# A change to a kernel

A Trainium2 kernel in Tile for eight cores. Each change is traced through the code before it is run; then its result is given, and at the end why.

## The inputs

From the reference program:

~~~python
kernel_name = 'mk_conv_attn_hybrid_d2_conv_nchw768_r2_1fb899'
~~~

The reference program's inputs, by name, type and shape, before any split over the cores:

~~~text
x: bfloat16 [8, 384, 32, 32]
L0_conv_conv_w: bfloat16 [384, 412]
L0_conv_conv_b: bfloat16 [384]
L1_attn_Wq: bfloat16 [384, 384]
L1_attn_Wk: bfloat16 [384, 384]
L1_attn_Wv: bfloat16 [384, 384]
L1_attn_Wo: bfloat16 [384, 384]
L1_attn_bo: bfloat16 [384]
L1_ffn_in_weight: bfloat16 [1536, 384]
L1_ffn_in_bias: bfloat16 [1536]
L1_ffn_out_weight: bfloat16 [1536, 384]
~~~

## The kernel

This version passes the check below.

~~~python
from contextlib import ExitStack
from concourse import mybir
import concourse.bass as bass
from concourse.libnrt import (
    PhysicalAddress,
    get_dma_mask_from_physical,
    logical_to_physical_core_id,
)
BF = mybir.dt.bfloat16
F32 = mybir.dt.float32
ALU = mybir.AluOpType
AF = mybir.ActivationFunctionType
AX = mybir.AxisListType
ET = mybir.EngineType
N = 1024
C = 384
NH = 12
HID = 1536
SCALE = 32 ** (-0.5)
QW = 256
SENDS = [(0, 512), (512, 256), (768, 256)]
def input_shard_spec():
    return {"x": (("core_a", "core_b", "hbm"), None, None, None)}
def _ap(view, offset, dims):
    return bass.AP(view.tensor, view.offset + offset, [list(view.ap[0])] + dims)
def kernel(tc, ins, outs):
    nc = tc.nc
    out = outs[0]
    pid = nc.sync.partition_id()
    x = ins["x"].rearrange("o (j p) h w -> (o p) j (h w)", p=128)
    V, S, G, PE, SP = nc.vector, nc.scalar, nc.gpsimd, nc.tensor, nc.sync
    with (
        tc.sbuf_pool(name="const", bufs=1) as cp,
        tc.sbuf_pool(name="acts", bufs=1) as ap_,
        tc.sbuf_pool(name="work", bufs=2) as wp,
        tc.sbuf_pool(name="pT", bufs=8) as pp,
        tc.psum_pool(name="ring", bufs=3) as rp,
        tc.psum_pool(name="acc", bufs=1) as accp,
        ExitStack() as es,
    ):
        def ring(dt=F32, name="ring"):
            return rp.tile([128, 2, 512 if dt == F32 else 1024], dt, name=name, tag="ring")
        tail = [False]
        def bank(tag, dt=F32):
            if tail[0] and tag == "fb":
                return ring(dt, "tb")[:, 0, :]
            return accp.tile([128, 512 if dt == F32 else 1024], dt, name=tag, tag=tag)
        pro = ExitStack()
        scr = pro.enter_context(tc.sbuf_pool(name="scr", bufs=1))
        S.preload_act_table_set("natural_log_exp_and_others")
        xs = scr.tile([128, 3, N], BF, name="xs")
        SP.dma_start(out=xs[:, 0], in_=x[:, 0])
        S.dma_start(out=xs[:, 1], in_=x[:, 1])
        SP.dma_start(out=xs[:, 2], in_=x[:, 2])
        wc_nat = scr.tile([128, 3, C + 28], BF, name="wc_nat")
        SP.dma_start(out=wc_nat[:], in_=ins["L0_conv_conv_w"].rearrange("(m p) c -> p m c", p=128))
        w_nat = {}
        for nm in ("Wq", "Wk", "Wv"):
            w_nat[nm] = scr.tile([128, 3, C], BF, name=f"{nm}_nat")
            SP.dma_start(out=w_nat[nm][:], in_=ins[f"L1_attn_{nm}"].rearrange("(m p) c -> p m c", p=128))
        bias_nat = cp.tile([18, 128], BF, name="bias_nat")
        SP.dma_start(out=bias_nat[0:3], in_=ins["L0_conv_conv_b"].rearrange("(m p) -> m p", p=128))
        SP.dma_start(out=bias_nat[3:6], in_=ins["L1_attn_bo"].rearrange("(m p) -> m p", p=128))
        SP.dma_start(out=bias_nat[6:18], in_=ins["L1_ffn_in_bias"].rearrange("(m p) -> m p", p=128))
        idf = scr.tile([128, 128], F32, name="idf")
        G.memset(idf[:], 0.0)
        G.affine_select(out=idf[:], in_=idf[:], pattern=[[-1, 128]], compare_op=ALU.not_equal,
                        fill=1.0, base=0, channel_multiplier=1)
        ident = cp.tile([128, 128], BF, name="ident")
        G.tensor_copy(out=ident[:], in_=idf[:])
        gind = scr.tile([128, 3, 32], F32, name="gind")
        G.memset(gind[:], 1.0 / 12)
        for j in range(3):
            G.affine_select(out=gind[:, j], in_=gind[:, j], pattern=[[-12, 32]], compare_op=ALU.is_ge,
                            fill=0.0, base=128 * j, channel_multiplier=1)
            G.affine_select(out=gind[:, j], in_=gind[:, j], pattern=[[12, 32]], compare_op=ALU.is_ge,
                            fill=0.0, base=11 - 128 * j, channel_multiplier=-1)
        gindT = scr.tile([32, C], F32, name="gindT")
        G.memset(gindT[:], 1.0)
        G.affine_select(out=gindT[:], in_=gindT[:], pattern=[[1, C]], compare_op=ALU.is_ge,
                        fill=0.0, base=0, channel_multiplier=-12)
        G.affine_select(out=gindT[:], in_=gindT[:], pattern=[[-1, C]], compare_op=ALU.is_ge,
                        fill=0.0, base=11, channel_multiplier=12)
        mean_w = cp.tile([128, 128], BF, name="mean_w")
        G.memset(mean_w[:], 1.0 / C)
        ones_w = cp.tile([128, 128], BF, name="ones_w")
        G.memset(ones_w[:], 1.0)
        mask = cp.tile([128, 32], BF, name="mask")
        maskf = cp.tile([128, 32], F32, name="maskf")
        G.memset(maskf[:], 0.0)
        for q in range(4):
            G.affine_select(out=maskf[:], in_=maskf[:], pattern=[[-1, 32]], compare_op=ALU.not_equal,
                            fill=1.0, base=-32 * q, channel_multiplier=1)
        G.tensor_copy(out=mask[:], in_=maskf[:])
        fpad = scr.tile([128, 3, 38, 38], BF, name="fpad")
        G.memset(fpad[:, :, 0:3, :], 0.0)
        G.memset(fpad[:, :, 35:38, :], 0.0)
        G.memset(fpad[:, :, 3:35, 0:3], 0.0)
        G.memset(fpad[:, :, 3:35, 35:38], 0.0)
        invf = scr.tile([28, 104 + N + 104], BF, name="invf")
        G.memset(invf[:, 0:104], 0.0)
        G.memset(invf[:, 104 + N:], 0.0)
        def transpose_w_pe(src):
            pt = ring(BF, "ptw")
            for m in range(3):
                for j in range(3):
                    col = (j % 2) * C + m * 128
                    PE.transpose(pt[:, j // 2, col:col + 128], src[:, m, j * 128:(j + 1) * 128], ident[:])
            return pt
        def ptw_a(dst, pt, cpy):
            cpy(out=dst[:, 0:2, :], in_=pt[:, 0, 0:2 * C].rearrange("p (j c) -> p j c", j=2))
        def ptw_b(dst, pt, cpy):
            cpy(out=dst[:, 2, :], in_=pt[:, 1, 0:C])
        def row_sums(w, m, rs):
            junk = wp.tile([128, C], BF, name="junk", tag="junk")
            S.activation(out=junk[:], in_=w[:, m, :], func=AF.Copy, scale=-1.0 / C, accum_out=rs[:, m:m + 1])
        ms = es.enter_context(tc.manual_schedule(engines={ET.PE, ET.Activation, ET.DVE}))
        st = wp.tile([128, 3, 2, 6], F32, name="st")
        mv = wp.tile([128, 3, 2], F32, name="mv")
        for j in (0, 2):
            for hh in range(2):
                V.bn_stats(out=st[:, j, hh, :], in_=xs[:, j, hh * 512:(hh + 1) * 512])
            V.bn_aggr(out=mv[:, j, :], in_=st[:, j].rearrange("p a b -> p (a b)"))
        junkx = scr.tile([128, N], BF, name="junkx")
        junky = scr.tile([128, N], BF, name="junky")
        S.activation(out=junkx[:], in_=xs[:, 1], func=AF.Square, scale=1.0 / 32, accum_out=mv[:, 1, 1:2])
        S.activation(out=junky[:], in_=xs[:, 1], func=AF.Copy, scale=1.0 / 1024, accum_out=mv[:, 1, 0:1])
        sq = wp.tile([128, 2], F32, name="sq")
        m02 = mv[:, 0:3:2, :]
        V.tensor_mul(out=sq[:], in0=m02[:, :, 0], in1=m02[:, :, 0])
        V.tensor_add(out=m02[:, :, 1], in0=m02[:, :, 1], in1=sq[:])
        wcT = scr.tile([128, 3, C], BF, name="wcT")
        ptw = transpose_w_pe(wc_nat)
        pg = bank("fb")
        for j in (1, 0, 2):
            PE.matmul(pg[0:32, 0:2], lhsT=gind[:, j, :], rhs=mv[:, j, :], start=(j == 1), stop=(j == 2))
        rsum = {}
        for nm in ("Wq", "Wk", "Wv"):
            rsum[nm] = cp.tile([128, 3], F32, name=f"rs{nm}")
        def center_w(nm):
            for m in range(3):
                G.tensor_scalar(out=w_nat[nm][:, m, :], in0=w_nat[nm][:, m, :], scalar1=rsum[nm][:, m:m + 1], scalar2=1.0,
                                op0=ALU.add, op1=ALU.mult)
        gs = wp.tile([32, 4], F32, name="gs")
        V.tensor_copy(out=gs[:, 0:2], in_=pg[0:32, 0:2])
        V.tensor_mul(out=gs[:, 2:3], in0=gs[:, 0:1], in1=gs[:, 0:1])
        V.scalar_tensor_tensor(out=gs[:, 2:3], in0=gs[:, 1:2], scalar=1e-5, in1=gs[:, 2:3], op0=ALU.add, op1=ALU.subtract)
        ptw_b(wcT, ptw, V.tensor_copy)
        for m in range(3):
            row_sums(w_nat["Wq"], m, rsum["Wq"])
        S.activation(out=gs[:, 3:4], in_=gs[:, 2:3], func=AF.Ln)
        ab = wp.tile([32, 2], F32, name="ab")
        S.activation(out=ab[:, 0:1], in_=gs[:, 3:4], func=AF.Exp, scale=-0.5)
        V.scalar_tensor_tensor(out=ab[:, 1:2], in0=gs[:, 0:1], scalar=-1.0, in1=ab[:, 0:1], op0=ALU.mult, op1=ALU.mult)
        for m in range(3):
            row_sums(w_nat["Wk"], m, rsum["Wk"])
        ptw_a(wcT, ptw, V.tensor_copy)
        center_w("Wq")
        ptq = transpose_w_pe(w_nat["Wq"])
        wT = {nm: cp.tile([128, 3, C], BF, name=f"{nm}T") for nm in ("Wq", "Wk", "Wv")}
        center_w("Wk")
        pg2 = bank("pvden")
        for j in range(3):
            PE.matmul(pg2[:, 2 * j:2 * j + 2], lhsT=gindT[:, j * 128:(j + 1) * 128], rhs=ab[:], start=True, stop=True)
        abc = wp.tile([128, 3, 2], F32, name="abc")
        V.tensor_copy(out=abc[:], in_=pg2[:, 0:6].rearrange("p (j t) -> p j t", t=2))
        biasT = cp.tile([128, 18], F32, name="biasT")
        pb = bank("fb", BF)
        PE.transpose(pb[:, 0:18], bias_nat[:], ident[0:18, 0:18])
        wccT = scr.tile([28, C], BF, name="wccT")
        pb2 = bank("pvden", BF)
        for m in range(3):
            PE.transpose(pb2[0:28, m * 128:(m + 1) * 128], wc_nat[:, m, C:C + 28], ident[:])
        S.copy(out=biasT[:], in_=pb[:, 0:18])
        S.copy(out=wccT[:], in_=pb2[0:28, 0:C])
        f2 = scr.tile([128, 3, N], BF, name="f2")
        fin = fpad[:, :, 3:35, 3:35]
        for j in range(3):
            V.tensor_scalar(out=fin[:, j], in0=xs[:, j].rearrange("p (r c) -> p r c", c=32), scalar1=abc[:, j, 0:1],
                            scalar2=abc[:, j, 1:2], op0=ALU.mult, op1=ALU.add)
        for j in range(2):
            S.activation(out=f2[:, j], in_=xs[:, j], func=AF.Square, scale=abc[:, j, 0:1], bias=abc[:, j, 1:2])
        for m in range(3):
            junkv = wp.tile([128, C], BF, name="junkv", tag="junkv")
            V.tensor_scalar(out=junkv[:], in0=w_nat["Wv"][:, m, :], scalar1=-1.0 / C, scalar2=None, op0=ALU.mult, op1=ALU.add,
                            accum_out=rsum["Wv"][:, m:m + 1])
        center_w("Wv")
        V.tensor_mul(out=f2[:, 2].rearrange("p (r c) -> p r c", c=32), in0=fin[:, 2], in1=fin[:, 2])
        gsb = scr.tile([128, 8, 266], BF, name="gsb")
        dg = scr.tile([128, 8, 28, 32], BF, name="dg")
        t16 = scr.tile([128, 8, 28, 16], BF, name="t16")
        t8 = scr.tile([128, 8, 28, 8], BF, name="t8")
        t4 = scr.tile([128, 8, 28, 4], BF, name="t4")
        mk = mask[:]
        def gram(bb):
            pgm = ring(F32, "pgm")
            b0 = 2 * bb
            for b2 in range(2):
                for j in range(3):
                    for q in range(4):
                        r = 4 * (b0 + b2) + q
                        PE.matmul(pgm[32 * q:32 * q + 32, b2, 0:266], lhsT=fpad[:, j, 3 + r, 3:35],
                                  rhs=fpad[:, j, r:r + 7, :].rearrange("p a b -> p (a b)"),
                                  start=(j == 0), stop=(j == 2), tile_position=(0, 32 * q))
            S.copy(out=gsb[:, b0:b0 + 2, :], in_=pgm[:, :, 0:266])
        def pick(E, bb):
            b0 = 2 * bb
            gv = gsb[:, b0:b0 + 2]
            for fam, (off, step) in enumerate(((0, 39), (3, 38), (6, 37), (3 * 38, 1))):
                E.tensor_mul(out=dg[:, b0:b0 + 2, fam * 7:(fam + 1) * 7, :],
                             in0=_ap(gv, off, [[266, 2], [step, 7], [1, 32]]),
                             in1=_ap(mk, 0, [[0, 2], [0, 7], [1, 32]]))
        def tree(E, bb):
            b0 = 2 * bb
            E.tensor_add(out=t16[:, b0:b0 + 2], in0=dg[:, b0:b0 + 2, :, 0:16], in1=dg[:, b0:b0 + 2, :, 16:32])
            E.tensor_add(out=t8[:, b0:b0 + 2], in0=t16[:, b0:b0 + 2, :, 0:8], in1=t16[:, b0:b0 + 2, :, 8:16])
            E.tensor_add(out=t4[:, b0:b0 + 2], in0=t8[:, b0:b0 + 2, :, 0:4], in1=t8[:, b0:b0 + 2, :, 4:8])
        gram(0)
        gram(1)
        ptw_a(wT["Wq"], ptq, S.copy)
        ptw_b(wT["Wq"], ptq, S.copy)
        pn = ring(F32, "pn")
        for hh in range(2):
            for j in range(3):
                PE.matmul(pn[0:28, hh, :], lhsT=ones_w[:, 0:28], rhs=f2[:, j, hh * 512:(hh + 1) * 512], start=(j == 0), stop=(j == 2))
        gram(2)
        gram(3)
        lnt = scr.tile([28, N], F32, name="lnt")
        pick(G, 3)
        pick(V, 0)
        tree(V, 0)
        V.tensor_scalar_max(out=lnt[:], in0=pn[0:28].rearrange("p a b -> p (a b)"), scalar1=1e-24)
        pick(V, 1)
        tree(V, 1)
        pick(V, 2)
        tree(V, 2)
        S.activation(out=lnt[:], in_=lnt[:], func=AF.Ln)
        S.activation(out=invf[:, 104:104 + N], in_=lnt[:], func=AF.Exp, scale=-0.5)
        invs = scr.tile([28, N], BF, name="invs")
        iv = invf[0:1, :]
        for fam, (off, step) in enumerate(((-99, 33), (-96, 32), (-93, 31), (-3, 1))):
            SP.dma_start(out=invs[7 * fam:7 * fam + 7, :],
                         in_=bass.AP(iv.tensor, iv.offset + 104 + off, [list(iv.ap[0]), [step, 7], [1, N]]))
        wo_nat = cp.tile([128, 3, C], BF, name="Wo_nat")
        SP.dma_start(out=wo_nat[:], in_=ins["L1_attn_Wo"].rearrange("(m p) c -> p m c", p=128))
        win_nat = cp.tile([128, 12, C], BF, name="win_nat")
        SP.dma_start(out=win_nat[:], in_=ins["L1_ffn_in_weight"].rearrange("(m p) c -> p m c", p=128))
        wout = cp.tile([128, 12, C], BF, name="wout")
        SP.dma_start(out=wout[:], in_=ins["L1_ffn_out_weight"].rearrange("(m p) c -> p m c", p=128))
        t = ap_.tile([128, 3, N], BF, name="t")
        for nm in ("Wk", "Wv"):
            ptq = transpose_w_pe(w_nat[nm])
            ptw_a(wT[nm], ptq, S.copy)
            ptw_b(wT[nm], ptq, S.copy)
        pcA, pcB, pcC = ring(F32, "pcA"), ring(F32, "pcB"), ring(F32, "pcC")
        pcD = bank("fb")
        pcv = {(0, 0): pcA[:, 0, :], (1, 0): pcA[:, 1, :], (0, 1): pcB[:, 0, :], (1, 1): pcB[:, 1, :],
               (2, 0): pcC[:, 0, :], (2, 1): pcD[:]}
        def conv_f(m, hh):
            for j in range(3):
                PE.matmul(pcv[m, hh], lhsT=wcT[:, j, m * 128:(m + 1) * 128],
                          rhs=fpad[:, j, 3 + 16 * hh:19 + 16 * hh, 3:35], start=(j == 0), stop=False)
            if m == 2:
                PE.matmul(pcv[m, hh], lhsT=ident[:], rhs=xs[:, m, hh * 512:(hh + 1) * 512], start=False, stop=False)
        for m, hh in ((0, 0), (1, 0), (2, 0), (0, 1), (1, 1), (2, 1)):
            conv_f(m, hh)
        V.tensor_mul(out=invs[:], in0=invs[:], in1=invf[:, 104:104 + N])
        tree(V, 3)
        corrT = scr.tile([28, N], BF, name="corrT")
        tsq = scr.tile([128, 3, N], BF, name="tsq")
        for hh in range(2):
            pc = bank("pvden")
            hs = slice(hh * 512, (hh + 1) * 512)
            for b in range(4 * hh, 4 * hh + 4):
                for q in range(4):
                    PE.matmul(pc[0:28, (b % 4) * 128:(b % 4 + 1) * 128], lhsT=t4[:, b, :, q], rhs=ident[:],
                              start=(q == 0), stop=(q == 3))
            V.tensor_mul(out=corrT[:, hs], in0=pc[0:28, :], in1=invs[:, hs])
            for m in (2, 0, 1):
                PE.matmul(pcv[m, hh], lhsT=wccT[:, m * 128:(m + 1) * 128], rhs=corrT[:, hs], start=False, stop=True)
            S.activation(out=t[:, 2, hs], in_=pcv[2, hh], func=AF.Identity, bias=biasT[:, 2:3])
            for m in (0, 1):
                V.scalar_tensor_tensor(out=t[:, m, hs], in0=pcv[m, hh], scalar=biasT[:, m:m + 1],
                                       in1=xs[:, m, hs], op0=ALU.add, op1=ALU.add)
            V.tensor_mul(out=tsq[:, 2, hs], in0=t[:, 2, hs], in1=t[:, 2, hs])
            for m in (0, 1):
                S.activation(out=tsq[:, m, hs], in_=t[:, m, hs], func=AF.Square)
        def ln_stats(pm, p2, src, srcsq):
            for j in range(3):
                PE.matmul(pm, lhsT=mean_w[:], rhs=src(j), start=(j == 0), stop=(j == 2))
            for j in range(3):
                PE.matmul(p2, lhsT=mean_w[:], rhs=srcsq(j), start=(j == 0), stop=(j == 2))
        def ln_var(pm, p2, w, mu_sq):
            mu = wp.tile([128, w], F32, name="ln_mu", tag=f"ln_mu{w}")
            mu_sq(mu[:], pm)
            V.scalar_tensor_tensor(out=mu[:], in0=p2, scalar=1e-5, in1=mu[:], op0=ALU.add, op1=ALU.subtract)
            V.tensor_scalar_max(out=mu[:], in0=mu[:], scalar1=1e-5)
            return mu
        def ln_rstd(dst, mu):
            S.activation(out=mu[:], in_=mu[:], func=AF.Ln)
            S.activation(out=dst, in_=mu[:], func=AF.Exp, scale=-0.5)
        def sq_act(o, i):
            S.activation(out=o, in_=i, func=AF.Square)
        def sq_dve(o, i):
            V.tensor_copy(out=o, in_=i)
            G.tensor_mul(out=o, in0=o, in1=o)
        rstd = ap_.tile([128, N], BF, name="rstd")
        qT = ap_.tile([128, 3, N], BF, name="qT")
        kT = ap_.tile([128, 3, N], BF, name="kT")
        vv = ap_.tile([128, 8, C], BF, name="vv")
        rT = wp.tile([128, 8], F32, name="rT")
        def proj_qk(dst, nm, m, hh, ps):
            hs = slice(hh * 512, (hh + 1) * 512)
            for j in range(3):
                PE.matmul(ps, lhsT=wT[nm][:, j, m * 128:(m + 1) * 128], rhs=t[:, j, hs], start=(j == 0), stop=(j == 2))
            V.tensor_mul(out=dst[:, m, hs], in0=ps, in1=rstd[:, hs])
        def mm_v(b, ps):
            for j in range(3):
                PE.matmul(ps, lhsT=t[:, j, b * 128:(b + 1) * 128], rhs=wT["Wv"][:, j, :], start=(j == 0), stop=(j == 2))
        def ev_v(b, ps, E):
            if E is S:
                S.activation(out=vv[:, b, :], in_=ps, func=AF.Copy, scale=rT[:, b:b + 1])
            else:
                V.tensor_scalar(out=vv[:, b, :], in0=ps, scalar1=rT[:, b:b + 1], scalar2=None, op0=ALU.mult)
        def rstd_cols(hh, pr):
            for b in range(4 * hh, 4 * hh + 4):
                PE.matmul(pr[:, b:b + 1], lhsT=rstd[0:1, b * 128:(b + 1) * 128], rhs=ones_w[0:1, 0:1], start=True, stop=True)
            V.tensor_copy(out=rT[:, 4 * hh:4 * hh + 4], in_=pr[:, 4 * hh:4 * hh + 4])
        h0, h1 = slice(0, 512), slice(512, 1024)
        pms = ring(F32, "pms")
        ln_stats(pms[:, 0, :], pms[:, 1, :], lambda j: t[:, j, h0], lambda j: tsq[:, j, h0])
        pm_, p2_ = bank("pvden"), bank("fb")
        ps = ring(F32, "pqk")
        for nm, o in (("Wk", ps[:, 0, :]), ("Wq", ps[:, 1, :])):
            for j in range(3):
                PE.matmul(o, lhsT=wT[nm][:, j, 0:128], rhs=t[:, j, h0], start=(j == 0), stop=(j == 2))
        mu0 = ln_var(pms[:, 0, :], pms[:, 1, :], 512, sq_act)
        ln_stats(pm_[:], p2_[:], lambda j: t[:, j, h1], lambda j: tsq[:, j, h1])
        ln_rstd(rstd[:, h0], mu0)
        V.tensor_mul(out=kT[:, 0, h0], in0=ps[:, 0, :], in1=rstd[:, h0])
        V.tensor_mul(out=qT[:, 0, h0], in0=ps[:, 1, :], in1=rstd[:, h0])
        o_sb = ap_.tile([128, 3, N], BF, name="o_sb")
        t2 = ap_.tile([128, 3, N], BF, name="t2")
        n2 = ap_.tile([128, 3, N], BF, name="n2")
        winT = cp.tile([128, 3, HID], BF, name="winT")
        WoT = cp.tile([128, 3, C], BF, name="WoT")
        def scores(c, g, kp):
            units = []
            for hp in range(2):
                units.append(ring(F32, "s"))
            for k2 in range(2):
                kb = 2 * kp + k2
                for h in range(4):
                    PE.matmul(units[h // 2][:, h % 2, k2 * QW:(k2 + 1) * QW],
                              lhsT=kT[32 * h:32 * h + 32, g, kb * 128:(kb + 1) * 128],
                              rhs=qT[32 * h:32 * h + 32, g, c * QW:(c + 1) * QW], start=True, stop=True,
                              tile_position=(32 * h, 0))
            return units
        def exps(units):
            pts = []
            for u in units:
                pt = pp.tile([128, 2, 2, QW], BF, name="pt", tag="pt")
                S.activation(out=pt[:].rearrange("p h k q -> p h (k q)"), in_=u[:], func=AF.Exp, scale=SCALE)
                pts.append(pt)
            return pts
        def pvden(acc, g, kp, pts):
            for k2 in range(2):
                kb = 2 * kp + k2
                for h in range(4):
                    PE.matmul(acc[32 * h:32 * h + 32, 0:QW], lhsT=vv[:, kb, (4 * g + h) * 32:(4 * g + h + 1) * 32],
                              rhs=pts[h // 2][:, h % 2, k2, :], start=(kb == 0), stop=False, tile_position=(0, 32 * h))
                for h in range(4):
                    PE.matmul(acc[32 * h:32 * h + 32, QW:2 * QW], lhsT=ones_w[:, 0:32],
                              rhs=pts[h // 2][:, h % 2, k2, :], start=False, stop=(kb == 7), tile_position=(0, 32 * h))
        def normalise(acc, c, g, last):
            if last:
                rec = wp.tile([128, QW], F32, name="rec", tag="rec")
                S.activation(out=rec[:], in_=acc[:, QW:2 * QW], func=AF.Ln)
                S.activation(out=rec[:], in_=rec[:], func=AF.Exp, scale=-1.0)
                V.tensor_mul(out=o_sb[:, g, c * QW:(c + 1) * QW], in0=acc[:, 0:QW], in1=rec[:])
                return
            pd = wp.tile([128, 2 * QW], F32, name="pd", tag="pd")
            V.tensor_copy(out=pd[:], in_=acc[:])
            def part(k):
                d = pd[:, QW + k * 128:QW + (k + 1) * 128]
                V.reciprocal(out=d, in_=d)
                G.tensor_mul(out=o_sb[:, g, c * QW + k * 128:c * QW + (k + 1) * 128], in0=pd[:, k * 128:(k + 1) * 128], in1=d)
            later.extend([lambda: part(0), lambda: part(1)])
        def fill_proj():
            items = [(kT, "Wk", 1, 0), 4, 5, (qT, "Wq", 1, 0), 6, 7, (kT, "Wk", 1, 1), (kT, "Wk", 2, 0), (qT, "Wq", 2, 0),
                     (kT, "Wk", 2, 1), (qT, "Wq", 0, 1), (qT, "Wq", 1, 1), (qT, "Wq", 2, 1)]
            for it in items:
                ps = bank("fb")
                if isinstance(it, int):
                    mm_v(it, ps[:, 0:C])
                    ev_v(it, ps[:, 0:C], V)
                else:
                    proj_qk(*it, ps)
                yield
        def fill_transpose(dst, src):
            for half in range(2):
                pt = bank("fb", BF)
                js = (0, 1) if half == 0 else (2,)
                for j in js:
                    for m in range(3):
                        PE.transpose(pt[:, (j % 2) * C + m * 128:(j % 2) * C + (m + 1) * 128],
                                     src[:, m, j * 128:(j + 1) * 128], ident[:])
                V.tensor_copy(out=dst[:, js[0]:js[0] + len(js), :],
                              in_=pt[:, 0:len(js) * C].rearrange("p (j c) -> p j c", j=len(js)))
                yield
        def fill_weights():
            yield from fill_transpose(WoT, wo_nat)
        def fill_win():
            for g4 in range(4):
                yield from fill_transpose(winT[:, :, g4 * C:(g4 + 1) * C], win_nat[:, 3 * g4:3 * g4 + 3, :])
        def where(c):
            for i, (s0, w) in enumerate(SENDS):
                if s0 <= c * QW < s0 + w:
                    return i, slice(c * QW - s0, (c + 1) * QW - s0)
        def fill_pre(c):
            qs = slice(c * QW, (c + 1) * QW)
            ci, cs = where(c)
            while "Wo" not in done or (c and f"pre{c - 1}" not in done):
                yield "blocked"
            for ms in ((0, 1), (2,)):
                po = bank("fb")
                for m in ms:
                    o = po[:, (m % 2) * QW:(m % 2 + 1) * QW]
                    for j in range(3):
                        PE.matmul(o, lhsT=WoT[:, j, m * 128:(m + 1) * 128], rhs=o_sb[:, j, qs], start=(j == 0), stop=(j == 2))
                for m in ms:
                    V.scalar_tensor_tensor(out=t2[:, m, qs], in0=po[:, (m % 2) * QW:(m % 2 + 1) * QW], scalar=biasT[:, 3 + m:4 + m],
                                           in1=t[:, m, qs], op0=ALU.add, op1=ALU.add)
                yield
            tq = wp.tile([128, 3, QW], BF, name="tq", tag="tq")
            V.tensor_mul(out=tq[:], in0=t2[:, :, qs], in1=t2[:, :, qs])
            yield from pause(1)
            pms = bank("fb")
            ln_stats(pms[:, 0:QW], pms[:, QW:2 * QW], lambda j: t2[:, j, qs], lambda j: tq[:, j, :])
            mu = wp.tile([128, QW], F32, name="mu", tag="mu2")
            V.tensor_copy(out=mu[:], in_=pms[:, 0:QW])
            V.tensor_mul(out=mu[:], in0=mu[:], in1=mu[:])
            V.scalar_tensor_tensor(out=mu[:], in0=pms[:, QW:2 * QW], scalar=1e-5, in1=mu[:], op0=ALU.add, op1=ALU.subtract)
            V.tensor_scalar_max(out=mu[:], in0=mu[:], scalar1=1e-5)
            yield
            yield from pause(2)
            r2 = wp.tile([128, QW], BF, name="r2", tag="r2")
            ln_rstd(r2[:], mu)
            V.tensor_mul(out=n2[:, :, qs], in0=t2[:, :, qs], in1=_ap(r2[:], 0, [[0, 3], [1, QW]]))
            yield from pause(1)
            h_ = hid[ci]
            while "win" not in done:
                yield "blocked"
            for k2 in range(6):
                ph = bank("fb")
                for i in range(2):
                    k = 2 * k2 + i
                    for j in range(3):
                        PE.matmul(ph[:, i * QW:(i + 1) * QW], lhsT=winT[:, j, k * 128:(k + 1) * 128], rhs=n2[:, j, qs],
                                  start=(j == 0), stop=(j == 2))
                for i in range(2):
                    k = 2 * k2 + i
                    V.tensor_scalar(out=h_[:, k, cs], in0=ph[:, i * QW:(i + 1) * QW], scalar1=biasT[:, 6 + k:7 + k],
                                    scalar2=None, op0=ALU.add)
                yield
        def fill_out(ci):
            s0, w = SENDS[ci]
            h_ = hid[ci]
            while not {"pre0", "pre1"} <= done:
                yield "blocked"
            for k in (0, 4, 8):
                S.activation(out=h_[:, k:k + 4], in_=h_[:, k:k + 4], func=AF.Gelu)
            for m in range(3):
                py = bank("fb")
                for k in range(12):
                    PE.matmul(py[:, 0:w], lhsT=wout[:, k, m * 128:(m + 1) * 128], rhs=h_[:, k, :], start=(k == 0), stop=(k == 11))
                    if k % 3 == 2 and k < 11:
                        yield True
                V.tensor_add(out=yt[ci][:, m, :], in0=py[:, 0:w], in1=t2[:, m, s0:s0 + w])
                yield
        def phys(arm, r):
            return logical_to_physical_core_id(arm.logical - arm.logical % 8 + r, arm.node_id_4, trn_type="TRN2")
        def send(cc, ci):
            s0, w = SENDS[ci]
            for arm in tc.SwitchCoreId([ET.Pool], n=128):
                r = arm.logical % 8
                dst = phys(arm, 0)
                if r:
                    pa = PhysicalAddress.from_phys(dst)
                    cc.remote_dma(recv[ci][:, r - 1], yt[ci][:], remote_sem=cc.sems[ci], pid=pa.pnc,
                                  routing_id=pa.rid, dma_engine_mask=get_dma_mask_from_physical(phys(arm, r), dst))
                else:
                    tot = sum(bin(get_dma_mask_from_physical(phys(arm, q), dst)).count("1") for q in range(1, 8))
                    cc.wait_entry_barrier(synchronizes=[recv[0][:]])
                    cc.wait_inc(cc.sems[ci], tot, acquire=[recv[ci][:]])
            with tc.If(pid == 0):
                SP.dma_start(out=orr[:, 0, :, s0:s0 + w], in_=yt[ci][:])
                for j in range(3):
                    SP.dma_start(out=orr[:, 1:8, j, s0:s0 + w], in_=recv[ci][:, :, j])
        def pre_tail(c):
            qs = slice(c * QW, (c + 1) * QW)
            ci, cs = where(c)
            po = ring(F32, "po")
            po2 = ring(F32, "po2")
            tq = wp.tile([128, 3, QW], BF, name="tq", tag="tq")
            oo = [(po[:, 0], po[:, 1], po2[:, 0])[m][:, 0:QW] for m in range(3)]
            for m in range(3):
                for j in range(3):
                    PE.matmul(oo[m], lhsT=WoT[:, j, m * 128:(m + 1) * 128], rhs=o_sb[:, j, qs], start=(j == 0), stop=(j == 2))
            for m in range(3):
                V.scalar_tensor_tensor(out=t2[:, m, qs], in0=oo[m], scalar=biasT[:, 3 + m:4 + m], in1=t[:, m, qs],
                                       op0=ALU.add, op1=ALU.add)
                S.activation(out=tq[:, m, :], in_=t2[:, m, qs], func=AF.Square)
            pms = ring(F32, "pmt")
            ln_stats(pms[:, 0, 0:QW], pms[:, 1, 0:QW], lambda j: t2[:, j, qs], lambda j: tq[:, j, :])
            mu = ln_var(pms[:, 0, 0:QW], pms[:, 1, 0:QW], QW, sq_act)
            r2 = wp.tile([128, QW], BF, name="r2", tag="r2")
            ln_rstd(r2[:], mu)
            for j in range(3):
                V.tensor_mul(out=n2[:, j, qs], in0=t2[:, j, qs], in1=r2[:])
            S.activation(out=hid[1][:], in_=hid[1][:], func=AF.Gelu)
            h_ = hid[ci]
            for k4 in range(3):
                ph = ring(F32, "ph")
                for i in range(4):
                    k = 4 * k4 + i
                    o = ph[:, i // 2, (i % 2) * QW:(i % 2 + 1) * QW]
                    for j in range(3):
                        PE.matmul(o, lhsT=winT[:, j, k * 128:(k + 1) * 128], rhs=n2[:, j, qs], start=(j == 0), stop=(j == 2))
                for i in range(4):
                    k = 4 * k4 + i
                    S.activation(out=h_[:, k, cs], in_=ph[:, i // 2, (i % 2) * QW:(i % 2 + 1) * QW], func=AF.Gelu, bias=biasT[:, 6 + k:7 + k])
        def out_tail(ci, banks, share):
            s0, w = SENDS[ci]
            ys = []
            for m in range(3):
                py = banks(m)
                ys.append(py)
                for k in range(12):
                    PE.matmul(py[:, 0:w], lhsT=wout[:, k, m * 128:(m + 1) * 128], rhs=hid[ci][:, k, :], start=(k == 0), stop=(k == 11))
                if m != 0 or not share:
                    for m2 in ((0, 1) if m == 1 and share else (m,)):
                        V.tensor_add(out=yt[ci][:, m2, :], in0=ys[m2][:, 0:w], in1=t2[:, m2, s0:s0 + w])
        steps = [(c, g, kp) for c in range(4) for g in range(3) for kp in range(4)]
        v01 = ring(F32, "v01")
        for b in range(2):
            mm_v(b, v01[:, b, 0:C])
        units = scores(*steps[0])
        mu1 = ln_var(pm_[:], p2_[:], 512, sq_act)
        ln_rstd(rstd[:, h1], mu1)
        pr = bank("fb")
        rstd_cols(0, pr)
        pk1 = bank("pvden")
        for j in range(3):
            PE.matmul(pk1[:], lhsT=wT["Wk"][:, j, 0:128], rhs=t[:, j, h1], start=(j == 0), stop=(j == 2))
        pts = exps(units)
        for b in range(2):
            ev_v(b, v01[:, b, 0:C], V)
        units = scores(*steps[1])
        V.tensor_mul(out=kT[:, 0, h1], in0=pk1[:], in1=rstd[:, h1])
        for b in (2, 3):
            pv2 = bank(("fb", "pvden")[b % 2])
            mm_v(b, pv2[:, 0:C])
            ev_v(b, pv2[:, 0:C], V)
        pr = bank("fb")
        rstd_cols(1, pr)
        pro.close()
        late = es.enter_context(tc.sbuf_pool(name="late", bufs=1))
        recv = [late.tile([128, 7, 3, w], BF, name=f"recv{i}") for i, (_, w) in enumerate(SENDS)]
        yt = [late.tile([128, 3, w], BF, name=f"y{i}") for i, (_, w) in enumerate(SENDS)]
        orr = out.rearrange("b (j p) h w -> p b j (h w)", p=128)
        hid = [late.tile([128, 12, w], BF, name=f"hid{i}") for i, (_, w) in enumerate(SENDS)]
        def center_win(m):
            junkv = wp.tile([128, C], BF, name="junkv", tag="junkv")
            rs = wp.tile([128, 1], F32, name="rs", tag="rs")
            V.tensor_scalar(out=junkv[:], in0=win_nat[:, m, :], scalar1=-1.0 / C, scalar2=None, op0=ALU.mult, op1=ALU.add, accum_out=rs[:])
            G.tensor_scalar(out=win_nat[:, m, :], in0=win_nat[:, m, :], scalar1=rs[:], scalar2=1.0, op0=ALU.add, op1=ALU.mult)
        cur = [0]
        def pause(n):
            t0 = cur[0]
            while cur[0] < t0 + n:
                yield "blocked"
        fillers = [(0, fill_proj(), "proj"), (9, fill_weights(), "Wo")]
        later = []
        holder = []
        done = set()
        with tc.collective(replica_groups=[list(range(8))], shared_outs=[r[:] for r in recv], sems=len(SENDS)) as cc:
            def run_filler(i, n):
                while n > 0:
                    progressed = False
                    for f in list(holder) or [f for f in fillers if f[0] <= i]:
                        r = next(f[1], "end")
                        if r == "blocked":
                            continue
                        progressed = True
                        if r == "end":
                            fillers.remove(f)
                            holder.clear()
                            done.add(f[2])
                            if f[2] == "out0":
                                send(cc, 0)
                        else:
                            n -= 1
                            holder[:] = [f] if r else []
                            if not r:
                                fillers.remove(f)
                                fillers.append(f)
                        break
                    if not progressed:
                        return
            prev = pts
            acc = None
            for i in range(1, len(steps) + 1):
                c, g, kp = steps[i - 1]
                cur[0] = i
                if 4 <= i < 16:
                    center_win(i - 4)
                if i < len(steps):
                    pts = exps(units)
                if i + 1 < len(steps):
                    units = scores(*steps[i + 1])
                n = 2 if i < 4 else (1 if i < 12 else 1.5)
                k = int(n * (i + 1)) - int(n * i)
                if k == 2:
                    run_filler(i, 1)
                if kp == 0:
                    acc = bank("pvden")
                pvden(acc, g, kp, prev)
                if kp == 3:
                    normalise(acc, c, g, i == len(steps))
                    if g == 2 and c < 3:
                        fillers.append((i + 4, fill_pre(c), f"pre{c}"))
                        if c == 0:
                            fillers.append((i, fill_win(), "win"))
                        if c == 1:
                            fillers.append((i, fill_out(0), "out0"))
                prev = pts
                run_filler(i, 1)
                if kp != 3 and later:
                    later.pop(0)()
            while later:
                later.pop(0)()
            while fillers:
                cur[0] += 1
                tail[0] = True
                run_filler(1000, 100)
            pre_tail(3)
            pb_ = {}
            def banks1(m):
                if m == 0:
                    pb_[0] = bank("pvden")
                if m == 2:
                    pb_[2] = bank("fb")
                return (pb_[0][:, 0:QW], pb_[0][:, QW:], pb_[2] if m == 2 else None)[m]
            out_tail(1, banks1, True)
            send(cc, 1)
            out_tail(2, lambda m: ring(F32, "py")[:, 0, :], False)
            send(cc, 2)
~~~

## The check

Each version is built for the chip and then run in the instruction-level simulator with its race detector on. The run must end, and the outputs must be finite and agree with the reference within bounds. A version can fail by a data race, a semaphore race, a deadlock, NaN or inf, wrong values, a read of memory that it has not written, or a refusal by the build. The simulator fills memory that was never written with NaN and refuses most reads of bytes that still belong to an earlier tile. Tile gives a tile its slot at its first write; tiles of one tag take their slots in the order in which the code first writes them, while other ready work may be reordered; a deadlock over slots is found when the kernel is built.

## Change 1, to the kernel above

~~~diff
--- before.py
+++ after.py
@@ -18,6 +18,7 @@
 HID = 1536
 SCALE = 32 ** (-0.5)
 QW = 256
+LIMIT = 60.0
 SENDS = [(0, 512), (512, 256), (768, 256)]
 def input_shard_spec():
     return {"x": (("core_a", "core_b", "hbm"), None, None, None)}
@@ -62,7 +63,7 @@
         SP.dma_start(out=bias_nat[0:3], in_=ins["L0_conv_conv_b"].rearrange("(m p) -> m p", p=128))
         SP.dma_start(out=bias_nat[3:6], in_=ins["L1_attn_bo"].rearrange("(m p) -> m p", p=128))
         SP.dma_start(out=bias_nat[6:18], in_=ins["L1_ffn_in_bias"].rearrange("(m p) -> m p", p=128))
-        idf = scr.tile([128, 128], F32, name="idf")
+        idf = cp.tile([128, 128], F32, name="idf")
         G.memset(idf[:], 0.0)
         G.affine_select(out=idf[:], in_=idf[:], pattern=[[-1, 128]], compare_op=ALU.not_equal,
                         fill=1.0, base=0, channel_multiplier=1)
@@ -81,6 +82,9 @@
                         fill=0.0, base=0, channel_multiplier=-12)
         G.affine_select(out=gindT[:], in_=gindT[:], pattern=[[-1, C]], compare_op=ALU.is_ge,
                         fill=0.0, base=11, channel_multiplier=12)
+        onef = cp.tile([128, 1], F32, name="onef")
+        G.memset(onef[:], 1.0)
+        regs = {}
         mean_w = cp.tile([128, 128], BF, name="mean_w")
         G.memset(mean_w[:], 1.0 / C)
         ones_w = cp.tile([128, 128], BF, name="ones_w")
@@ -92,6 +96,12 @@
             G.affine_select(out=maskf[:], in_=maskf[:], pattern=[[-1, 32]], compare_op=ALU.not_equal,
                             fill=1.0, base=-32 * q, channel_multiplier=1)
         G.tensor_copy(out=mask[:], in_=maskf[:])
+        hself = cp.tile([128, 4], F32, name="hself")
+        G.memset(hself[:], 1.0)
+        G.affine_select(out=hself[:], in_=hself[:], pattern=[[-32, 4]], compare_op=ALU.is_ge, fill=0.0, base=0, channel_multiplier=1)
+        G.affine_select(out=hself[:], in_=hself[:], pattern=[[32, 4]], compare_op=ALU.is_ge, fill=0.0, base=31, channel_multiplier=-1)
+        hsel = cp.tile([128, 4], BF, name="hsel")
+        G.tensor_copy(out=hsel[:], in_=hself[:])
         fpad = scr.tile([128, 3, 38, 38], BF, name="fpad")
         G.memset(fpad[:, :, 0:3, :], 0.0)
         G.memset(fpad[:, :, 35:38, :], 0.0)
@@ -121,10 +131,9 @@
             for hh in range(2):
                 V.bn_stats(out=st[:, j, hh, :], in_=xs[:, j, hh * 512:(hh + 1) * 512])
             V.bn_aggr(out=mv[:, j, :], in_=st[:, j].rearrange("p a b -> p (a b)"))
-        junkx = scr.tile([128, N], BF, name="junkx")
-        junky = scr.tile([128, N], BF, name="junky")
-        S.activation(out=junkx[:], in_=xs[:, 1], func=AF.Square, scale=1.0 / 32, accum_out=mv[:, 1, 1:2])
-        S.activation(out=junky[:], in_=xs[:, 1], func=AF.Copy, scale=1.0 / 1024, accum_out=mv[:, 1, 0:1])
+        f2 = scr.tile([128, 3, N], BF, name="f2")
+        S.activation(out=f2[:, 0], in_=xs[:, 1], func=AF.Square, scale=1.0 / 32, accum_out=mv[:, 1, 1:2])
+        S.activation(out=f2[:, 1], in_=xs[:, 1], func=AF.Copy, scale=1.0 / 1024, accum_out=mv[:, 1, 0:1])
         sq = wp.tile([128, 2], F32, name="sq")
         m02 = mv[:, 0:3:2, :]
         V.tensor_mul(out=sq[:], in0=m02[:, :, 0], in1=m02[:, :, 0])
@@ -173,7 +182,6 @@
             PE.transpose(pb2[0:28, m * 128:(m + 1) * 128], wc_nat[:, m, C:C + 28], ident[:])
         S.copy(out=biasT[:], in_=pb[:, 0:18])
         S.copy(out=wccT[:], in_=pb2[0:28, 0:C])
-        f2 = scr.tile([128, 3, N], BF, name="f2")
         fin = fpad[:, :, 3:35, 3:35]
         for j in range(3):
             V.tensor_scalar(out=fin[:, j], in0=xs[:, j].rearrange("p (r c) -> p r c", c=32), scalar1=abc[:, j, 0:1],
@@ -387,6 +395,12 @@
                 G.tensor_mul(out=o_sb[:, g, c * QW + k * 128:c * QW + (k + 1) * 128], in0=pd[:, k * 128:(k + 1) * 128], in1=d)
             later.extend([lambda: part(0), lambda: part(1)])
         def fill_proj():
+            def square(nm, g, hh, E):
+                w_, src = (0, qT) if nm == "Wq" else (1, kT)
+                hs = slice(hh * 512, (hh + 1) * 512)
+                E.tensor_mul(out=hid[0][:, 6 * w_ + 2 * g + hh, :], in0=src[:, g, hs], in1=src[:, g, hs])
+            for nm, hh in (("Wk", 0), ("Wk", 1), ("Wq", 0)):
+                square(nm, 0, hh, G)
             items = [(kT, "Wk", 1, 0), 4, 5, (qT, "Wq", 1, 0), 6, 7, (kT, "Wk", 1, 1), (kT, "Wk", 2, 0), (qT, "Wq", 2, 0),
                      (kT, "Wk", 2, 1), (qT, "Wq", 0, 1), (qT, "Wq", 1, 1), (qT, "Wq", 2, 1)]
             for it in items:
@@ -396,7 +410,73 @@
                     ev_v(it, ps[:, 0:C], V)
                 else:
                     proj_qk(*it, ps)
+                    square(*it[1:], V if it[0] is qT and it[3] else G)
                 yield
+        def fill_flag():
+            while "proj" not in done:
+                yield "blocked"
+            nq = wp.tile([128, 2, 12], F32, name="nq")
+            for w_ in range(2):
+                pn2 = bank("fb")
+                for b in range(8):
+                    for g in range(3):
+                        PE.matmul(pn2[:, b * 12 + 4 * g:b * 12 + 4 * g + 4], lhsT=hid[0][:, 6 * w_ + 2 * g + b // 4, (b % 4) * 128:(b % 4 + 1) * 128],
+                                  rhs=hsel[:], start=True, stop=True)
+                V.tensor_reduce(out=nq[:, w_, :], in_=pn2[:, 0:96].rearrange("p (b h) -> p h b", h=12), op=ALU.max, axis=AX.X)
+                yield
+            yield from pause(1)
+            pn3 = bank("fb")
+            for w_ in range(2):
+                PE.transpose(pn3[0:12, w_ * 128:(w_ + 1) * 128], nq[:, w_, :], idf[:])
+            nm2 = wp.tile([12, 2], F32, name="nm2")
+            V.tensor_reduce(out=nm2[:], in_=pn3[0:12, 0:256].rearrange("p (w t) -> p w t", w=2), op=ALU.max, axis=AX.X)
+            bad = wp.tile([12, 1], F32, name="bad")
+            V.tensor_mul(out=bad[:], in0=nm2[:, 0:1], in1=nm2[:, 1:2])
+            V.tensor_scalar(out=bad[:], in0=bad[:], scalar1=(LIMIT / SCALE) ** 2, scalar2=None, op0=ALU.is_le)
+            V.tensor_scalar(out=bad[:], in0=bad[:], scalar1=-1.0, scalar2=1.0, op0=ALU.mult, op1=ALU.add)
+            yield from pause(1)
+            pf = bank("fb")
+            PE.matmul(pf[0:1, 0:1], lhsT=bad[:], rhs=onef[0:12, 0:1], start=True, stop=True)
+            flag = ap_.tile([1, 1], mybir.dt.int32, name="flag")
+            V.tensor_copy(out=flag[:], in_=pf[0:1, 0:1])
+            yield from pause(1)
+            regs["bad"] = nc.values_load(flag[0:1, 0:1], engines=[ET.PE, ET.Activation, ET.DVE], min_val=0, max_val=12)
+        def exact_chunk(c):
+            with tc.If(regs["bad"] > 0):
+                for g in range(3):
+                    acc = bank("pvden")
+                    neg = wp.tile([128, QW], BF, name="neg", tag="neg")
+                    for h in range(4):
+                        r = slice(32 * h, 32 * h + 32)
+                        r1 = slice(32 * h, 32 * h + 1)
+                        mx = wp.tile([128, 2, 2], F32, name="mx", tag="mx")
+                        for qt in range(2):
+                            for hh in range(2):
+                                sc = bank("fb")
+                                q0 = c * QW + qt * 128
+                                PE.matmul(sc[:], lhsT=qT[r, g, q0:q0 + 128], rhs=kT[r, g, hh * 512:(hh + 1) * 512],
+                                          start=True, stop=True, tile_position=(32 * h, 0))
+                                V.tensor_reduce(out=mx[:, qt, hh:hh + 1], in_=sc[:], op=ALU.max, axis=AX.X)
+                        mb = wp.tile([128, 2], BF, name="mb", tag="mb")
+                        V.tensor_reduce(out=mb[:], in_=mx[:], op=ALU.max, axis=AX.X)
+                        pt_ = bank("fb", BF)
+                        for qt in range(2):
+                            PE.transpose(pt_[0:1, qt * 128:(qt + 1) * 128], mb[:, qt:qt + 1], ident[:])
+                        V.tensor_scalar(out=neg[r1, :], in0=pt_[0:1, 0:QW], scalar1=-1.0, scalar2=None, op0=ALU.mult)
+                        for kb in range(8):
+                            sc = bank("fb")
+                            PE.matmul(sc[:, 0:QW], lhsT=kT[r, g, kb * 128:(kb + 1) * 128], rhs=qT[r, g, c * QW:(c + 1) * QW],
+                                      start=True, stop=False, tile_position=(32 * h, 0))
+                            PE.matmul(sc[:, 0:QW], lhsT=ones_w[r1, :], rhs=neg[r1, :], start=False, stop=True, tile_position=(32 * h, 0))
+                            pe_ = wp.tile([128, QW], BF, name="pe_", tag="pe_")
+                            S.activation(out=pe_[:], in_=sc[:, 0:QW], func=AF.Exp, scale=SCALE)
+                            PE.matmul(acc[r, 0:QW], lhsT=vv[:, kb, (4 * g + h) * 32:(4 * g + h + 1) * 32], rhs=pe_[:],
+                                      start=(kb == 0), stop=False, tile_position=(0, 32 * h))
+                            PE.matmul(acc[r, QW:2 * QW], lhsT=ones_w[:, 0:32], rhs=pe_[:],
+                                      start=False, stop=(kb == 7), tile_position=(0, 32 * h))
+                    rec = wp.tile([128, QW], F32, name="rec", tag="rec")
+                    V.reciprocal(out=rec[:], in_=acc[:, QW:2 * QW])
+                    V.tensor_mul(out=o_sb[:, g, c * QW:(c + 1) * QW], in0=acc[:, 0:QW], in1=rec[:])
         def fill_transpose(dst, src):
             for half in range(2):
                 pt = bank("fb", BF)
@@ -420,7 +500,7 @@
         def fill_pre(c):
             qs = slice(c * QW, (c + 1) * QW)
             ci, cs = where(c)
-            while "Wo" not in done or (c and f"pre{c - 1}" not in done):
+            while "Wo" not in done or f"exact{c}" not in done or (c and f"pre{c - 1}" not in done):
                 yield "blocked"
             for ms in ((0, 1), (2,)):
                 po = bank("fb")
@@ -580,7 +660,7 @@
             t0 = cur[0]
             while cur[0] < t0 + n:
                 yield "blocked"
-        fillers = [(0, fill_proj(), "proj"), (9, fill_weights(), "Wo")]
+        fillers = [(0, fill_proj(), "proj"), (0, fill_flag(), "flag"), (10, fill_weights(), "Wo")]
         later = []
         holder = []
         done = set()
@@ -628,6 +708,14 @@
                 pvden(acc, g, kp, prev)
                 if kp == 3:
                     normalise(acc, c, g, i == len(steps))
+                    if (g == 0 and c) or i == len(steps):
+                        while later:
+                            later.pop(0)()
+                        while holder or "flag" not in done:
+                            cur[0] += 1
+                            run_filler(i, 1)
+                        exact_chunk(c if g else c - 1)
+                        done.add(f"exact{c if g else c - 1}")
                     if g == 2 and c < 3:
                         fillers.append((i + 4, fill_pre(c), f"pre{c}"))
                         if c == 0:
~~~

### Trace

1. Hunks in order.
 - A constant `LIMIT`.
 - `idf` moves from `scr` to `cp`.
 - New `cp` tiles `onef`, `hself`, `hsel`, and a dict `regs`.
 - `junkx`/`junky` go. `f2` is made earlier and takes the two junk outputs.
 - `fill_proj` adds squares of qT/kT into `hid[0]`.
 - `fill_flag` is new: `fb` banks, tiles `nq`, `nm2`, `bad`, `flag`, and a register load on PE, Activation and DVE.
 - `exact_chunk(c)` is new: a `tc.If` body using `pvden`, `fb`, `neg`, `mx`, `mb`, `pe_`, `rec`, `o_sb`.
 - `fill_pre` also waits on `exact{c}`.
 - The filler list gains `flag`, and Wo starts at 10.
 - The main loop drains `later` and the holder, then calls `exact_chunk`.

2. Space. Old sums per partition: cp about 40492, ap_ 45056, pp 16384, wp about 2 × 11012 = 22024, scr 87872. Together that is 211828 against about 212,800, so bytes matter.
 - New in cp: 512 + 4 + 16 + 8 = 540. New in ap_: 4.
 - New in wp: 2 × (96 + 8 + 4 + 512 + 16 + 4 + 512) = 2304.
 - scr loses 512 + 4096 = 4608. The net is 1760 bytes less at the scr peak, and rounding of the small tiles costs a few hundred.
 - `late` is 43008 + 6144 + 24576 = 73728, against a new scr of 83264, so the second phase is not the peak. It fits.

3. `f2` as junk. `S.activation(out=f2[:, 0]...)` and `f2[:, 1]` are written early. The real squares for j = 0, 1 are written later, also by S, and nothing reads between. Plane 2 is written by V only. The matmuls on `f2` are issued after all three, so they see real squares.

4. Selector masks. For `hself`, the first select keeps p − 32h ≥ 0 and the second keeps 31 − p + 32h ≥ 0. Column h is therefore one on partitions 32h..32h+31, and `hsel` is its bf16 copy. `onef` is fully written. `idf` lives in `cp`, so the transpose after `pro.close()` reads live bytes.

5. Are all twelve planes of `hid[0]` written before the flag matmuls?
 - The index is 6*w_ + 2*g + hh. The opening loop gives Wk (0,0), Wk (0,1), Wq (0,0): planes 6, 7, 0.
 - The items give Wk (1,0), (1,1), (2,0), (2,1): 8, 9, 10, 11. Wq (1,0), (2,0), (0,1), (1,1), (2,1) gives 2, 4, 1, 3, 5. All twelve are covered.
 - `it[1:]` is (nm, m, hh), which matches the signature. `hid` is bound before the generator first runs at i = 1.
 - kT[:, 0, h1] was written before `pro.close()`. `fill_flag` waits for `"proj" in done`. The later `h_` writes in `fill_pre(0)` are tracked write-after-read.

6. Flag operands.
 - `pn2` columns reach 7*12 + 8 + 4 = 96. Each matmul starts and stops alone. The Trainium skill's PSUM page says `first_mm` clears bits, not data, so earlier columns stay.
 - The reduce gives [128, 12] into `nq[:, w_, :]`.
 - The fp32 transposes write pn3[0:12, 0:256], and the reduce gives [12, 2].
 - `bad` becomes 1 − (product ≤ limit).
 - The [12,1] × [12,1] matmul gives one element, copied as int32 to `flag`. GpSimd touches no PSUM here.

7. Does every engine in the If body hold the register? The load names PE, Activation and DVE. The body issues `PE.matmul`, `PE.transpose`, `V.*` and `S.activation` only, with no G or SP. `regs["bad"]` is set before `flag` enters `done`, and the first use waits for that. The builder's details of the load are not printed.

8. Filler schedule.
 - Trips i = 1..3 run two items each, six in all. i = 4 runs `(kT, "Wk", 1, 1)`, needed by step 6 scores at i = 5. i = 5 and 6 run kT and qT (2,0), needed by step 8 at i = 7. i = 7 runs kT (2,1), needed at i = 9.
 - A blocked flag costs no n.
 - Wo takes i = 10, the last proj item i = 11. qT half 1 is first needed at step 24.
 - Could `fill_win` read uncentred rows? It starts at i = 12, and trips 12..15 give at most 1 + 2 + 1 + 2 = 6 yields, that is g4 ≤ 2, rows ≤ 8, centred at i = 12. Rows 9..11 are read from i = 16, after `center_win(11)` at i = 15. Order holds.

9. Drain loop. At i = 16, `while holder or "flag" not in done` raises `cur[0]` each pass, so every `pause` in the flag ends. `cur[0] = i` later lowers it, which only prolongs a pause; the tail loop counts up again. At i = 28, 40 and 48 only an `out0` holder can remain. That generator never yields "blocked" while holding, and reaches a plain yield. No Python hang.

10. Gating. i = 16 handles chunk 0, i = 28 chunk 1, i = 40 chunk 2, i = 48 (g = 2) chunk 3. `fill_pre(0..2)` starts at 16, 28, 40 and finds its name added just before `run_filler`. `fill_out(0)` waits for pre0 and pre1. `pre_tail(3)` follows chunk 3. The Pool writes of `o_sb` that the body overwrites are popped from `later` in earlier trips, so they stand before the body's overwrite in program order.

11. Slots around the If. `pvden` with one slot: the current acc is read by `normalise` before `bank("pvden")` in the body. `fb`: every filler reads its bank before a plain yield, and the `yield True` case is drained by the `holder` test. Two ring tiles may be live across the If, but the body takes no ring tile. No slot cycle.

12. Body operands.
 - Score tiles are [128, 512] with K = 32 at row 32h.
 - Maxima go to fp32 `mx`, then bf16 `mb`. This is a max and not a sum, so no low-precision accumulation.
 - Transposes bf16 to bf16 put 256 values on partition 0, and V writes them to partition 32h.
 - The K = 1 matmul reads only `neg[r1]`, just written, with the same row tile as its partner.
 - Do different row tiles write one bank together? The skill's PSUM page warns of that. Each new `fb` tile waits for the previous tile's DVE or ACT read, which follows the previous PE write, so no overlap.
 - acc: `start` at kb = 0 clears the quadrant's bits, and the denominator columns then overwrite. Each h is its own quadrant, so nothing is lost. `rec` and `o_sb` read filled columns.

13. Values. The threshold is (60/0.1768)² ≈ 115200 on a product of squared norms. If it is not exceeded, the results are the old ones. If it is exceeded, the body computes the same softmax shifted by a near-maximum, which cancels in the ratio. Either branch agrees.

14. Weighing. No fault follows from the printed lines. The riskiest new access is the early use of `hid[0]` with its later reuse, closed by `while "proj" not in done` and by tracked dependencies. The conditional region on three manually ordered engines leaves residual build risk. The forecast is a pass.

Verdict before the run: it passes the check (chance of passing: 77 in 100).

### Result

The version passed the check.

## Why change 1 passed

A near version read memory that it had not written, or went out of bounds:

~~~text
concourse.bass_interp.WorkerFailure: Worker process crashed during simulation: 1 (exit code 1), 2 (exit code 1), 3 (exit code 1), 4 (exit code 1), 5 (exit code 1), 6 (exit code 1), 7 (exit code 1), 8 (exit code 1)
Worker 1 raised RuntimeError: Attempt to read data for sbuf tensor qT_563 (id: 64) accessed memory that's partially uninitialized
(The other workers' errors are in this exception's `raised`, and on stderr.)
~~~

From that version to this one (the hunks that bear on the fault; 3 others are left out):

~~~diff
--- before.py
+++ after.py
@@ -396,4 +396,10 @@
             later.extend([lambda: part(0), lambda: part(1)])
         def fill_proj():
+            def square(nm, g, hh, E):
+                w_, src = (0, qT) if nm == "Wq" else (1, kT)
+                hs = slice(hh * 512, (hh + 1) * 512)
+                E.tensor_mul(out=hid[0][:, 6 * w_ + 2 * g + hh, :], in0=src[:, g, hs], in1=src[:, g, hs])
+            for nm, hh in (("Wk", 0), ("Wk", 1), ("Wq", 0)):
+                square(nm, 0, hh, G)
             items = [(kT, "Wk", 1, 0), 4, 5, (qT, "Wq", 1, 0), 6, 7, (kT, "Wk", 1, 1), (kT, "Wk", 2, 0), (qT, "Wq", 2, 0),
                      (kT, "Wk", 2, 1), (qT, "Wq", 0, 1), (qT, "Wq", 1, 1), (qT, "Wq", 2, 1)]
@@ -405,14 +411,9 @@
                 else:
                     proj_qk(*it, ps)
+                    square(*it[1:], V if it[0] is qT and it[3] else G)
                 yield
         def fill_flag():
-            sqs = []
-            for w_, src in enumerate((qT, kT)):
-                sqt = hid[0][:, 6 * w_:6 * w_ + 6, :]
-                for g in range(3):
-                    sv = src[:, g].rearrange("p (a b) -> p a b", a=2)
-                    G.tensor_mul(out=sqt[:, 2 * g:2 * g + 2], in0=sv, in1=sv)
-                sqs.append(sqt)
-            yield from pause(6)
+            while "proj" not in done:
+                yield "blocked"
             nq = wp.tile([128, 2, 12], F32, name="nq")
             for w_ in range(2):
@@ -660,5 +661,5 @@
             while cur[0] < t0 + n:
                 yield "blocked"
-        fillers = [(0, fill_proj(), "proj"), (8, fill_flag(), "flag"), (9, fill_weights(), "Wo")]
+        fillers = [(0, fill_proj(), "proj"), (0, fill_flag(), "flag"), (10, fill_weights(), "Wo")]
         later = []
         holder = []
~~~

The easiest break is squaring a projection before it exists. Trips 1 to 3 run two `fill_proj` items each and trips 4 to 7 one each, so ten of thirteen are done before trip 8. The three left are `(qT, "Wq", 0, 1), (qT, "Wq", 1, 1), (qT, "Wq", 2, 1)`.

In the near version `(8, fill_flag(), "flag")` becomes eligible at trip 8. `fillers.append(f)` has moved proj behind it, so flag runs first. Its `sv = src[:, g]` spans all 1024 columns, and `enumerate((qT, kT))` starts with `qT`, group 0, whose second half is one of those three. That is the `qT` of the message, "partially uninitialized". The message names no instruction, so the first `G.tensor_mul` is the likely reader.

Here `square(*it[1:], ...)` stands right after `proj_qk(*it, ps)` and reads exactly the half just issued. The three opening squares read halves written before the generator first runs. `while "proj" not in done` holds the flag matmuls until all twelve planes of `hid[0]` have their writers.

The deciding rule comes from the code and the message: a read must be traced after the write that fills its bytes. A wait cannot repair a read placed ahead of its writer. Whether the run took the `tc.If` body is not shown.

On a chip. No chip run of this version is shown, and a pass in the simulator leaves that open.

The trace in hindsight. The forecast was right. Step 5 decided it: it counted all twelve planes, noted that `kT[:, 0, h1]` was already written, and quoted the `proj` gate. Step 8 supplied the trips, ending with the last proj item at trip 11. 

The space totals recount: 211828 before, and 1760 bytes less after. The result settles the build doubts in steps 2, 7 and 14. Step 7 left the register load's details to unprinted builder code. Step 13's claim for the branch above the limit is not settled, since no output shows that the body ran. Step 14 named the reuse of `hid[0]` as riskiest; the near failure lay one operand earlier, at the `qT` source, which step 5's pairing covers.

To carry over. When a scheduled generator gains a read of a tile that another generator fills piece by piece, work out by hand which pieces are issued at the trip where the read first runs, including the queue's rotation. Check that each read spans only those pieces.
